# A change to a kernel

A Trainium2 kernel in raw Bass. Each change is traced through the code before it is run; then its result is given, and at the end why.

## The inputs

From the reference program:

~~~python
kernel_name = 'mk_gnn_resnorm_d4_gnn_r16_ef6dd1'
~~~

The reference program's inputs, by name, type and shape:

~~~text
x: float32 [6250, 32]
src: int32 [100000]
dst: int32 [100000]
edge_attr_3: float32 [100000, 3]
node_vec1: float32 [6250, 1]
L0_gnn_stn1_w: float32 [125, 1, 64]
L0_gnn_stn1_b: float32 [64]
L0_gnn_stn2_w: float32 [125, 64, 64]
L0_gnn_stn2_b: float32 [64]
L0_gnn_stn3_w: float32 [64, 64]
L0_gnn_stn3_b: float32 [64]
L0_gnn_stn4_w: float32 [64, 3]
L0_gnn_stn4_b: float32 [3]
L0_gnn_conv_w: float32 [125, 32, 32]
L0_gnn_conv_b: float32 [32]
L1_gnn_W1: float32 [32, 36]
L1_gnn_a_src1: float32 [6, 6]
L1_gnn_a_dst1: float32 [6, 6]
L1_gnn_b1: float32 [36]
L1_gnn_W2: float32 [36, 36]
L1_gnn_a_src2: float32 [6, 6]
L1_gnn_a_dst2: float32 [6, 6]
L1_gnn_b2: float32 [36]
L1_gnn_W3: float32 [36, 192]
L1_gnn_a_src3: float32 [6, 32]
L1_gnn_a_dst3: float32 [6, 32]
L1_gnn_b3: float32 [32]
L2_gnn_W1: float32 [33, 64]
L2_gnn_b1: float32 [64]
L2_gnn_W2: float32 [64, 32]
L2_gnn_b2: float32 [32]
~~~

## The kernel

This version passes the check below. Parts that the changes do not touch are left out, as marked.

~~~python
import concourse.bass as bass
from concourse import mybir
from contextlib import ExitStack
F32 = mybir.dt.float32
I32 = mybir.dt.int32
BF16 = mybir.dt.bfloat16
F16 = mybir.dt.float16
ALU = mybir.AluOpType
ACT = mybir.ActivationFunctionType
AXX = mybir.AxisListType.X
RMAX = bass.bass_isa.ReduceOp.max
RADD = bass.bass_isa.ReduceOp.add
BIG = 3.0e38
P = 128
def gnn_stack_kernel(nc, t, out, stop=None):
    N, FX = t["x"].shape
    E = t["src"].shape[0]
    NT = 7 * -(-N // (7 * P))
    TB = 7
    NB = NT // TB
    NP = NT * P
    PAD = NP - 1
    J = 56 * -(-E // (56 * P))
    EP = J * P
    LASTP, LASTC = E // J, E % J
    CH = 28
    CC = 14
    KD, D3 = 5, 3
    K3 = KD ** D3
    K3P = (KD - 1) * KD * KD
    H1 = t["L0_gnn_stn1_w"].shape[2]
    NH, NC = t["L1_gnn_a_src1"].shape
    HC = NH * NC
    HW = NH + HC
    HW3 = NH + NH * HC
    HID = t["L2_gnn_W1"].shape[1]
    FG = FX + 1
    ST = 14
    SW = J // ST
    UN = 4
    QR, QK = 112, 7
    SEVEN = 7
    DMP = EP + 1
    PITCH = 25 * 256
    HALF = NP // 2
# ... lines 46 to 51 stand in the diff
    def sem(name):
        if name not in sems:
            sems[name] = ctx.enter_context(nc.semaphore(name))
        return sems[name]
    class Counted:
        def __init__(self, name):
            self.sem, self.base = sem(name), 0
    def counted(name):
        if name not in counts:
            counts[name] = Counted(name)
        return counts[name]
    uid, n_sweeps = [0], [0]
    def sb(st, name, shape, dt=F32, side=None):
        uid[0] += 1
        return st.enter_context(nc.sbuf_tensor(f"{name}_{uid[0]}", shape, dt, side=side))
    def ps(st, name, shape, dt=F32):
        uid[0] += 1
        return st.enter_context(nc.psum_tensor(f"{name}_{uid[0]}", shape, dt))
    def dram(name, shape):
        return nc.dram_tensor(name, shape, F32, kind="Internal").ap()
    def edges_of(d, w):
        return d[0:EP, :].rearrange("(p j) w -> p j w", p=P)
    def nodes_of(d):
        return d.rearrange("(t p) w -> p t w", p=P)
    with ctx:
        sorted1 = dram("sorted1", [EP, 8])
        run_basis = dram("run_basis", [EP + 1, K3])
        run_stn2 = dram("run_stn2", [EP + 1, H1])
        run_conv = dram("run_conv", [EP + 1, FX])
        run_gat = dram("run_gat", [EP + 1, HW + NH])
        run_gat3 = dram("run_gat3", [EP + 1, HW3 + NH])
        starts_t = dram("starts_t", [DMP + NP, 4])
        starts_h = dram("starts_h", [DMP + NP, NH])
        z_stn2 = dram("z_stn2", [NP * K3, H1])
        z_conv = dram("z_conv", [NP * K3P, 2 * FX])
        tab_t = dram("tab_t", [NP, 4])
        tab_gat = dram("tab_gat", [NP, HW])
        tab_h = dram("tab_h", [NP, NH])
        tab_gcn1 = dram("tab_gcn1", [NP, FG])
        tab_gcn2 = dram("tab_gcn2", [NP, FX])
        adj = nc.dram_tensor("adj", [SPARE + EP, 1], F16, kind="Internal").ap()
        adj_rows = adj[0:NP * PITCH, :].rearrange("(t p d) o -> p t (d o)", p=P, d=PITCH)
        dve_step, act_step, pe_step, pool_step = (sem(n) for n in ("dve_step", "act_step", "pe_step", "pool_step"))
        keep_all = ctx
        ident = sb(keep_all, "ident", [P, P])
        upper = sb(keep_all, "upper", [P, P])
        strict = sb(keep_all, "strict", [P, P])
        ones = sb(keep_all, "ones", [P, P])
        lane = sb(keep_all, "lane", [P, 1])
        iota = sb(keep_all, "iota", [P, TB * P])
        xcur = sb(keep_all, "xcur", [P, NT, FX])
        deg_d = sb(keep_all, "deg_d", [P, NT])
        end_d = sb(keep_all, "end_d", [P, NT], I32)
        start_d = sb(keep_all, "start_d", [P, NT], I32)
        src_d = sb(keep_all, "src_d", [P, J], I32)
        keep_d = sb(keep_all, "keep_d", [P, J])
        open_d = sb(keep_all, "open_d", [P, 1])
        head_d = sb(keep_all, "head_d", [P, 1], I32)
        ex_dst = sb(keep_all, "ex_dst", [P, 1])
        ex_cnt = sb(keep_all, "ex_cnt", [P, 1])
        ex_src = sb(keep_all, "ex_src", [P, 1], I32)
        weights = {}
        for name in ("L0_gnn_stn3_w", "L0_gnn_stn4_w", "L1_gnn_W1", "L1_gnn_W2", "L1_gnn_W3", "L2_gnn_W1", "L2_gnn_W2"):
            weights[name] = (t[name], sb(keep_all, name, list(t[name].shape)))
        w1 = t["L0_gnn_stn1_w"].rearrange("k i o -> k (i o)")
        weights["L0_gnn_stn1_w"] = (w1, sb(keep_all, "stn1_w", [K3, H1]))
        W3H = NH // 2 * HC
        w3rows = t["L1_gnn_W3"].rearrange("i (h o) -> h i o", h=NH)
        w3a = sb(keep_all, "w3a", [W3H, FX])
        w3b = sb(keep_all, "w3b", [W3H, FX])
        bcast = {}
        for name in ("L0_gnn_stn1_b", "L0_gnn_stn2_b", "L0_gnn_stn3_b", "L0_gnn_stn4_b", "L0_gnn_conv_b",
                     "L1_gnn_b1", "L1_gnn_b2", "L1_gnn_b3", "L2_gnn_b1", "L2_gnn_b2",
                     "L1_gnn_a_src1", "L1_gnn_a_dst1", "L1_gnn_a_src2", "L1_gnn_a_dst2", "L1_gnn_a_src3", "L1_gnn_a_dst3"):
            a = t[name]
            if len(a.shape) == 2:
                a = a.rearrange("h c -> (h c)")
            bcast[name] = (a, sb(keep_all, name, [P, a.shape[0]]))
        def W(name):
            return weights[name][1]
# ... lines 132 to 135 left out
        def stage_load(payload, key_d, dst_i, zeros, negs, zero16):
# ... lines 137 to 141 left out
            with ExitStack() as st, nc.Block() as block:
# ... lines 143 to 146 left out
                c = counted("edge_load")
# ... lines 148 to 237 left out
        def load_constants(q, zeros, negs, zero16):
            c = counted("const_load")
# ... lines 240 to 265 left out
        def stage_rank(payload, dest, deg, zeros, negs, zero16):
# ... lines 267 to 269 left out
            with ExitStack() as st, nc.Block() as block:
# ... lines 271 to 280 left out
                first = [sb(st, f"first{b}", [P, ST, NT]) for b in range(2)]
# ... lines 282 to 284 left out
                counted_ = sb(st, "counted", [P, ST, NT])
# ... lines 286 to 296 left out
                c = [counted(f"scattered{b}") for b in range(2)]
# ... lines 298 to 305 left out
                def _(v):
# ... lines 307 to 326 left out
                    def make(b, step):
                        v.tensor_copy(keys.unsqueeze(3), digits[:, :, :, bass.ds(step, 1)]).then_inc(dve_step, 1)
# ... lines 329 to 337 left out
                    def split(b):
                        v.tensor_copy(parts[b][:, 0, :, :], first[b][:, :, :]).then_inc(dve_step, 1)
                        v.wait_ge(dve_step, 1)
                        v.sem_inc(dve_step, -1)
                        v.tensor_tensor(rest[:, :, :], first[b][:, :, :], parts[b][:, 0, :, :], ALU.subtract).then_inc(dve_step, 1)
# ... lines 343 to 381 left out
                    v.tensor_tensor(first[0][:, 0, :], run[:, :], cell(found, 0), ALU.add).then_inc(dve_step, 1)
                    v.wait_ge(dve_step, 1)
                    v.sem_inc(dve_step, -1)
                    for s_ in range(1, ST):
                        v.tensor_tensor(first[0][:, s_, :], first[0][:, s_ - 1, :], counted_[:, s_ - 1, :], ALU.add).then_inc(dve_step, 1)
# ... lines 387 to 391 left out
                    with v.Fori(0, steps) as it:
                        for b in range(2):
# ... lines 394 to 396 left out
                            v.tensor_tensor(halves(first[1 - b]), wide(table), halves(first[b]), ALU.add).then_inc(dve_step, 1)
# ... lines 398 to 411 left out
                            v.tensor_copy(rows[b][:, :, :].unsqueeze(2),
                                          payload[:, :, :].rearrange("p (s i) w -> p s i w", s=ST)[:, :, bass.ds(it * 2 + b, 1), :])
# ... lines 414 to 443 left out
                def _(pe):
# ... lines 445 to 476 left out
                    with pe.Fori(0, steps):
                        for b in range(2):
# ... lines 479 to 484 left out
                            for n, (lo, hi) in enumerate(units):
# ... lines 486 to 501 left out
                def _(g):
                    with g.Fori(0, steps):
                        for b in range(2):
                            g.wait_ge(sem(f"ranked{b}"), 1)
                            g.sem_inc(sem(f"ranked{b}"), -1)
                            for k in range(ST):
                                g.indirect_dma_start(out=dest, out_offset=bass.IndirectOffsetOnAxis(ap=at[b][:, k:k + 1], axis=0),
                                                     in_=rows[b][:, k, :], in_offset=None).then_inc(c[b].sem, 16)
                @block.sync
                def _(sp):
# ... lines 512 to 521 left out
                    sp.wait_ge(counted("const_load").sem, counted("const_load").base)
# ... lines 523 to 580 left out
        def stage_order(key, next_head_src, next_is_int, keep, open_, head):
            with ExitStack() as st, nc.Block() as block:
# ... lines 583 to 585 left out
                c = counted("order_load")
# ... lines 587 to 618 left out
        def summed_sweep(gathers, ch, width, produce, dest, keep, tail, decay_in_psum=False, pool=None, pairs=None):
            steps = J // ch // 2
            with ExitStack() as st, nc.Block() as block:
# ... lines 622 to 625 left out
                c = [counted(f"gathered{b}_{n_sweeps[0] // 3}") for b in range(2)]
                n_sweeps[0] += bool(gathers)
                cs = [counted(f"stored{b}") for b in range(2)]
# ... lines 629 to 632 left out
                def _(g):
                    if gathers:
                        with g.Fori(0, steps):
                            for b in range(2):
                                g.wait_ge(sem(f"indices_staged{b}"), 1)
                                g.sem_inc(sem(f"indices_staged{b}"), -1)
                                for k in range(ch):
                                    for n, (table, _, bufs, view) in enumerate(gathers):
                                        g.indirect_dma_start(
                                            out=view(bufs[b], k), out_offset=None, in_=table,
                                            in_offset=bass.IndirectOffsetOnAxis(ap=at[n][b][:, k:k + 1], axis=0)
# ... lines 644 to 651 left out
                def _(sp):
# ... lines 653 to 656 left out
                    with sp.Fori(0, steps) as it:
                        for b in range(2):
                            sp.wait_ge(sem(f"chunk_done{b}"), 1)
                            sp.sem_inc(sem(f"chunk_done{b}"), -1)
                            sp.dma_start(edges_of(dest, width)[:, bass.ds(it * (2 * ch) + b * ch, ch), :],
# ... lines 662 to 668 left out
                def _(a):
                    def stage(b, col):
                        for n, (_, idx, _, _) in enumerate(gathers):
                            last = a.copy(at[n][b][:, :], idx[:, bass.ds(col, ch)])
# ... lines 673 to 676 left out
                    def spread_keep(col):
                        a.copy(decay[:, :, 1:ch], keep[:, bass.ds(col + 1, ch - 1)].unsqueeze(1).to_broadcast([P, width, ch - 1])).then_inc(act_step, 1)
# ... lines 679 to 718 left out
                def _(v):
# ... lines 720 to 726 left out
                    with v.Fori(0, steps) as it:
                        for b in range(2):
# ... lines 729 to 739 left out
                            v.scalar_tensor_tensor(sums[b][:, :, 0], tail[:, :], keep[:, bass.ds(col, 1)], sums[b][:, :, 0],
# ... lines 741 to 762 left out
        def stage_ends(run, ends_i, open_, got, tail_rhs, tails):
# ... lines 764 to 766 left out
            with ExitStack() as st, nc.Block() as block:
# ... lines 768 to 770 left out
                c = counted("ends_gathered")
                @block.gpsimd
                def _(g):
                    for k in range(NT):
                        g.indirect_dma_start(out=got[:, k, :], out_offset=None, in_=run,
                                             in_offset=bass.IndirectOffsetOnAxis(ap=ends_i[:, k:k + 1], axis=0)).then_inc(c.sem, 16)
                @block.vector
                def _(v):
# ... lines 779 to 781 left out
                    with v.Fori(0, NB) as it:
# ... lines 783 to 791 left out
                        v.tensor_copy(tails[:, bass.ds(it * TB, TB), :], acc[:, :, 0:FT]).then_inc(dve_step, 1)
# ... lines 793 to 806 left out
        def stage_linear(arr, parts, width, res):
            stride = P if width <= P else 2 * P
            n_acc = 2 if width <= P else 1
            with ExitStack() as st, nc.Block() as block:
                turned = [[sb(st, f"turned{n}{b}", [hi - lo, TB, P]) for b in range(2)] for n, (lo, hi, _) in enumerate(parts)]
# ... lines 812 to 815 left out
                def _(pe):
                    def product(it):
# ... lines 818 to 822 left out
                        for k in range(TB):
                            for n, (_, _, w) in enumerate(parts):
# ... lines 825 to 827 left out
                    for i, (it, n) in enumerate(items):
# ... lines 829 to 839 left out
                def _(a):
                    for i, (it, n) in enumerate(items):
# ... lines 842 to 872 left out
        def copy_out(pairs):
            with nc.Block() as block:
                c = counted("copied_out")
# ... lines 876 to 881 left out
        def stage_pairs(payload, at_a, val_a):
            with ExitStack() as st, nc.Block() as block:
# ... lines 884 to 891 left out
                base = sb(st, "base", [P, 1])
                spare_i = sb(st, "spare_i", [P, J], I32)
                dump_i = sb(st, "dump_i", [P, J], I32)
                c = counted("prev_load")
                @block.sync
                def _(sp):
                    sp.wait_ge(sem("prev_cleared"), 1)
                    sp.sem_inc(sem("prev_cleared"), -1)
                    with nc.allow_non_contiguous_dma(reason="two values per partition"):
                        sp.dma_start(prev[1:P, :], sorted1[J - 1:EP - 1, 0:2][0::J, :]).then_inc(c.sem, 16)
                    sp.wait_ge(c.sem, c.base + 16)
                    sp.sem_inc(sem("prev_in"), 1)
                c.base += 16
                @block.vector
                def _(v):
                    v.memset(prev[:, :], -1.0).then_inc(sem("prev_cleared"), 1)
                    v.memset(same[:, 0:1], 0.0)
                    v.memset(unit[:, :], 1.0)
                    v.memset(dump_i[:, :], SPARE)
                    v.tensor_scalar(base[:, :], lane[:, :], float(J), None, ALU.mult)
                    v.tensor_copy(key_i[:, :], payload[:, :, 1])
                    v.tensor_tensor(near[:, 1:J], payload[:, 1:J, 1], payload[:, 0:J - 1, 1], ALU.is_equal)
                    v.tensor_tensor(same[:, 1:J], payload[:, 1:J, 0], payload[:, 0:J - 1, 0], ALU.is_equal).then_inc(dve_step, 1)
                    v.wait_ge(dve_step, 1)
                    v.sem_inc(dve_step, -1)
                    v.tensor_tensor(same[:, 1:J], same[:, 1:J], near[:, 1:J], ALU.mult)
                    v.tensor_scalar(low_i[:, :], key_i[:, :], 255, None, ALU.bitwise_and)
                    v.tensor_scalar(key_i[:, :], key_i[:, :], 8, None, ALU.logical_shift_right)
                    v.tensor_scalar(run[:, :], iota[:, 0:J], base[:, 0:1], None, ALU.add).then_inc(dve_step, 1)
                    v.wait_ge(dve_step, 1)
                    v.sem_inc(dve_step, -1)
                    v.tensor_copy(spare_i[:, :], run[:, :])
                    v.tensor_copy(near[:, :], key_i[:, :]).then_inc(dve_step, 1)
                    v.wait_ge(dve_step, 1)
                    v.sem_inc(dve_step, -1)
                    v.tensor_tensor(dump_i[:, :], dump_i[:, :], spare_i[:, :], ALU.bitwise_or)
                    v.tensor_tensor_scan(run[:, :], same[:, :], unit[:, :], 0.0, ALU.mult, ALU.add).then_inc(dve_step, 1)
                    v.wait_ge(dve_step, 1)
                    v.sem_inc(dve_step, -1)
                    v.tensor_copy(val_a[:, :], run[:, :])
                    v.scalar_tensor_tensor(near[:, :], payload[:, :, 0], float(PITCH // 256), near[:, :], ALU.mult, ALU.add).then_inc(dve_step, 1)
                    v.wait_ge(dve_step, 1)
                    v.sem_inc(dve_step, -1)
                    v.tensor_copy(key_i[:, :], near[:, :])
                    v.memset(unit[:, :], 0.0)
                    v.memset(run[:, 0:1], 1.0).then_inc(dve_step, 1)
                    v.wait_ge(dve_step, 1)
                    v.sem_inc(dve_step, -1)
                    v.tensor_tensor_scan(run[:, 1:J], same[:, 1:J], unit[:, 1:J], 1.0, ALU.mult, ALU.add)
                    v.tensor_scalar(at_a[:, :], key_i[:, :], 8, None, ALU.logical_shift_left).then_inc(dve_step, 1)
                    v.wait_ge(dve_step, 1)
                    v.sem_inc(dve_step, -1)
                    v.tensor_tensor(at_a[:, :], at_a[:, :], low_i[:, :], ALU.bitwise_or)
                    v.tensor_reduce(ex_cnt[:, :], run[:, :], AXX, ALU.add)
                    v.tensor_copy(ex_dst[:, :], payload[:, 0, 1:2])
                    v.tensor_copy(ex_src[:, :], payload[:, 0, 0:1])
                    v.wait_ge(sem("prev_in"), 1)
                    v.sem_inc(sem("prev_in"), -1)
                    v.tensor_tensor(prev[:, :], prev[:, :], payload[:, 0, 0:2], ALU.is_equal).then_inc(dve_step, 1)
                    v.wait_ge(dve_step, 1)
                    v.sem_inc(dve_step, -1)
                    v.tensor_tensor(cont[:, :], prev[:, 0:1], prev[:, 1:2], ALU.mult).then_inc(dve_step, 1)
                    v.wait_ge(dve_step, 1)
                    v.sem_inc(dve_step, -1)
                    v.tensor_tensor(ex_cnt[:, :], ex_cnt[:, :], cont[:, :], ALU.mult)
                    v.tensor_scalar(near[:, :], run[:, :], cont[:, 0:1], None, ALU.mult)
                    v.memset(unit[:, J - 1:J], 0.0)
                    v.tensor_copy(unit[:, 0:J - 1], same[:, 1:J]).then_inc(dve_step, 1)
                    v.wait_ge(dve_step, 1)
                    v.sem_inc(dve_step, -1)
                    v.tensor_tensor(near[:, :], near[:, :], unit[:, :], ALU.max).then_inc(dve_step, 1)
                    v.wait_ge(dve_step, 1)
                    v.sem_inc(dve_step, -1)
                    v.tensor_scalar(run[:, :], near[:, :], -1.0, None, ALU.add)
                    v.tensor_scalar(same[:, :], near[:, :], -1.0, None, ALU.mult).then_inc(dve_step, 1)
                    v.wait_ge(dve_step, 1)
                    v.sem_inc(dve_step, -1)
                    v.tensor_copy(key_i[:, :], run[:, :])
                    v.tensor_copy(low_i[:, :], same[:, :]).then_inc(dve_step, 1)
                    v.wait_ge(dve_step, 1)
                    v.sem_inc(dve_step, -1)
                    v.tensor_tensor(at_a[:, :], at_a[:, :], key_i[:, :], ALU.bitwise_and)
                    v.tensor_tensor(low_i[:, :], low_i[:, :], dump_i[:, :], ALU.bitwise_and).then_inc(dve_step, 1)
                    v.wait_ge(dve_step, 1)
                    v.sem_inc(dve_step, -1)
                    v.tensor_tensor(at_a[:, :], at_a[:, :], low_i[:, :], ALU.bitwise_or).then_inc(dve_step, 1)
# ... lines 978 to 987 stand in the diff
                self.extra = sb(st, "extra", [P, NP], F16)
                self.tile_in = [counted(f"tile_in{b}") for b in range(RING)]
                self.tile_used, self.hop_no = sem("tile_used"), 0
            def fetch(self, sp, n):
                half, t_ = divmod(n % (2 * NT), NT)
                if n >= RING:
                    sp.wait_ge(self.tile_used, n - RING + 1)
                sp.dma_start(self.ring[n % RING][:, :], adj_rows[:, t_, half * HALF:(half + 1) * HALF]).then_inc(self.tile_in[n % RING].sem, 16)
            def begin(self):
                with ExitStack() as st, nc.Block() as block:
                    wide = sb(st, "wide", [P, NP])
                    @block.sync
                    def _(sp):
                        for n in range(RING):
                            self.fetch(sp, n)
                    @block.gpsimd
                    def _(g):
                        g.iota(wide[:, :], pattern=[[1, NP]], base=0, channel_multiplier=0,
                               allow_small_or_imprecise_dtypes=True).then_inc(sem("wide_set"), 1)
                    @block.vector
                    def _(v):
                        v.wait_ge(sem("wide_set"), 1)
                        v.tensor_scalar(self.extra[:, :], wide[:, :], ex_dst[:, 0:1], ex_cnt[:, 0:1], ALU.is_equal, ALU.mult).then_inc(dve_step, 1)
                        v.wait_ge(dve_step, 1)
                        v.sem_inc(dve_step, -1)
            def hop(self, rows, tab, got, last):
                w = rows.shape[2]
                hop_no, n0 = self.hop_no, self.hop_no * 2 * NT
                self.hop_no += 1
                cut = NT // 2
                per = 512 // w
                groups = [(0, per), (per, cut), (cut, cut + per), (cut + per, NT)]
                with ExitStack() as st, nc.Block() as block:
                    parts = sb(st, "parts", [P, NT, 3, w], BF16)
                    left = sb(st, "left", [P, NT, w])
                    own = sb(st, "own", [P, w])
                    own_left = sb(st, "own_left", [P, w])
                    own_parts = sb(st, "own_parts", [P, 3, w], BF16)
                    fold = sb(st, "fold", [P, 3, w])
                    turned = sb(st, "turned_sums", [3 * w, NP])
                    acc = ps(st, "acc", [P, HB, 512])
                    back = ps(st, "back", [P, 512])
                    c = counted("rows_out")
                    ce = counted("extra_rows")
                    full, emptied_v, emptied_a = (counted(n) for n in ("bank_full", "bank_emptied_v", "bank_emptied_a"))
                    split, folded, group_in = (counted(n) for n in ("rows_split", "group_folded", "group_out"))
                    @block.sync
                    def _(sp):
                        sp.dma_start(nodes_of(tab), rows[:, :, :]).then_inc(c.sem, 16)
                        for n in range(n0 + RING, n0 + 2 * NT + (0 if last else RING)):
                            self.fetch(sp, n)
                    @block.gpsimd
                    def _(g):
                        g.wait_ge(c.sem, c.base + 16)
                        g.indirect_dma_start(out=own[:, :], out_offset=None, in_=tab,
                                             in_offset=bass.IndirectOffsetOnAxis(ap=ex_src[:, 0:1], axis=0)).then_inc(ce.sem, 16)
                    @block.vector
                    def _(v):
                        for n, (lo, hi) in enumerate(((0, cut), (cut, NT))):
                            v.tensor_copy(parts[:, lo:hi, 0, :], rows[:, lo:hi, :]).then_inc(dve_step, 1)
                            v.wait_ge(dve_step, 1)
                            v.sem_inc(dve_step, -1)
                            v.tensor_tensor(left[:, lo:hi, :], rows[:, lo:hi, :], parts[:, lo:hi, 0, :], ALU.subtract).then_inc(dve_step, 1)
                            v.wait_ge(dve_step, 1)
                            v.sem_inc(dve_step, -1)
                            v.tensor_copy(parts[:, lo:hi, 1, :], left[:, lo:hi, :]).then_inc(dve_step, 1)
                            v.wait_ge(dve_step, 1)
                            v.sem_inc(dve_step, -1)
                            v.tensor_tensor(left[:, lo:hi, :], left[:, lo:hi, :], parts[:, lo:hi, 1, :], ALU.subtract).then_inc(dve_step, 1)
                            v.wait_ge(dve_step, 1)
                            v.sem_inc(dve_step, -1)
                            v.tensor_copy(parts[:, lo:hi, 2, :], left[:, lo:hi, :]).then_inc(split.sem, 1)
                        for k in range(3):
                            v.tensor_scalar(own_left[:, 0:1], lane[:, :], -float(k * w), None, ALU.add).then_inc(dve_step, 1)
                            v.wait_ge(dve_step, 1)
                            v.sem_inc(dve_step, -1)
                            v.tensor_scalar(fold[:, k, :], iota[:, 0:w], own_left[:, 0:1], None, ALU.is_equal).then_inc(dve_step, 1)
                            v.wait_ge(dve_step, 1)
                            v.sem_inc(dve_step, -1)
                        v.tensor_tensor(fold[:, 0, :], fold[:, 0, :], fold[:, 1, :], ALU.add).then_inc(dve_step, 1)
# ... lines 1068 to 1089 left out
                        def group_back(n, psum):
                            lo, hi = groups[n]
# ... lines 1092 to 1108 left out
                    def _(pe):
                        nv, na = (HB + 1) // 2, HB // 2
                        def fold_group(n, psum):
                            lo, hi = groups[n]
# ... lines 1113 to 1226 left out
        def stage_expand(tab, starts, keep, head, spread):
            w = tab.shape[1]
            with nc.Block() as block:
                c, cl = counted("starts_sent"), counted("starts_loaded")
                base = c.base
                @block.gpsimd
                def _(g):
                    g.indirect_dma_start(out=spread[:, 0, :], out_offset=None, in_=tab,
                                         in_offset=bass.IndirectOffsetOnAxis(ap=head[:, 0:1], axis=0)).then_inc(c.sem, 16)
# ... lines 1236 to 1256 left out
        def spline_setup(pseudo, w8, units, starts, dst_f):
            with ExitStack() as st:
# ... lines 1259 to 1262 left out
                def f(v):
# ... lines 1264 to 1298 left out
                    for d, s in enumerate((KD * KD, KD, 1)):
# ... lines 1300 to 1310 left out
        class PairTable:
            def __init__(self, st, arr, kin, w_dram, fo, z):
# ... lines 1313 to 1323 left out
                self.stored = [counted(f"z_stored{a}") for a in range(self.n_blocks)]
# ... lines 1325 to 1334 left out
            def tensor(self, pe):
                for n, (lo, hi) in enumerate(self.turns):
# ... lines 1337 to 1345 left out
                with pe.Fori(0, self.tiles):
                    pe.wait_ge(sem("pair_cell_ready"), 1)
                    pe.sem_inc(sem("pair_cell_ready"), -1)
                    for plane in range(KD):
# ... lines 1350 to 1352 left out
                        for n, (lo, hi) in enumerate(self.pieces):
# ... lines 1354 to 1359 left out
            def next_cell(self, a, tile):
                a.copy(self.cell[:, :], self.flat[:, bass.ds(tile * self.nodes, self.nodes)]).then_inc(act_step, 1)
# ... lines 1362 to 1364 left out
            def scalar_begin(self, a):
                for n, (lo, hi) in enumerate(self.turns):
# ... lines 1367 to 1376 left out
            def scalar(self, a, tile, first, end, more):
                for plane in range(first, end):
# ... lines 1379 to 1385 left out
                    for slot in range(2):
                        if 0 <= plane - slot < self.n_blocks:
                            for n, (lo, hi) in enumerate(self.pieces):
# ... lines 1389 to 1394 left out
                    if plane > 0:
                        lo = (plane - 1) * KD * KD
                        a.dma_start(self.zv[:, bass.ds(tile, 1), lo:lo + KD * KD, :],
                                    self.blocks[plane - 1][:, :, :, :].rearrange("p u s o -> p u (s o)").unsqueeze(1)
                                    ).then_inc(self.stored[plane - 1].sem, 16)
                if end == KD and more:
# ... lines 1401 to 1404 left out
        class SplineTable:
            def __init__(self, st, arr, kin, w_dram, fo, z, paired):
# ... lines 1407 to 1420 left out
                self.stored = [counted(f"z_stored{a}") for a in range(self.n_blocks)]
# ... lines 1422 to 1424 left out
            def sync(self, sp):
                for plane in range(KD):
                    for n, (lo, hi) in enumerate(self.pieces):
# ... lines 1428 to 1433 left out
            def tensor(self, pe):
# ... lines 1435 to 1438 left out
                with pe.Fori(0, NB):
# ... lines 1440 to 1449 left out
                    for k in range(TB):
                        for plane in range(KD):
# ... lines 1452 to 1454 left out
                            for n, (lo, hi) in enumerate(self.pieces):
# ... lines 1456 to 1465 left out
            def drain(self, put, k, plane, slot, first, step):
                for n, (lo, hi) in list(enumerate(self.pieces))[first::step]:
# ... lines 1468 to 1485 left out
            def scalar(self, a):
                with a.Fori(0, NB) as it:
                    a.copy(self.tiles[:, :, :, :], self.arr[:, bass.ds(it * TB, TB), :].unsqueeze(2).to_broadcast([P, TB, 2, self.kin])).then_inc(act_step, 1)
# ... lines 1489 to 1500 left out
                    for k in range(TB):
                        for plane in range(KD):
# ... lines 1503 to 1521 left out
                            if full >= 0:
# ... lines 1523 to 1525 left out
                                first = full * KD * KD
                                a.dma_start(self.zv[:, bass.ds(it * TB + k, 1), first:first + KD * KD, :],
# ... lines 1528 to 1531 left out
        def stage_targets(tt, key, pseudo, spread, deg, pool):
# ... lines 1533 to 1536 left out
            with ExitStack() as st, nc.Block() as block:
# ... lines 1538 to 1557 left out
                def _(v):
# ... lines 1559 to 1583 left out
                    def make(b, col):
                        v.tensor_copy(keys, digits[:, :, bass.ds(col, CH)]).then_inc(dve_step, 1)
# ... lines 1586 to 1594 left out
                    def pick(b, col):
# ... lines 1596 to 1606 left out
                        v.tensor_reduce(moved[:, bass.ds(col, CH), :], prod[:, :, :, :], AXX, ALU.add).then_inc(dve_step, 1)
# ... lines 1608 to 1687 left out
        def stage_spline_sweep(z, fo, starts, w8, keep, run, tail, ch, table=None):
            with ExitStack() as st:
# ... lines 1690 to 1697 left out
                def produce(v, b, col, sums):
                    if paired:
                        pair = [ring[b][:, :, u, :, :] for u in (0, 1, KD, KD + 1)]
                        first = [(n, 1) for n in (0, 2, 4, 6)]
                    else:
                        pair = [ring[b][:, :, n, m * KD:m * KD + 2, :] for n in range(2) for m in range(2)]
                        first = [(n + 4 * m, 2) for n in range(2) for m in range(2)]
                    v.tensor_copy(wgt8, w8[:, bass.ds(col, ch), :]).then_inc(dve_step, 1)
# ... lines 1706 to 1708 left out
                    for n, (w0, step) in enumerate(first):
# ... lines 1710 to 1742 left out
        def stage_attention(al_d, ch, width, val_of, run, tail, tmax, neg):
# ... lines 1744 to 1746 left out
            with ExitStack() as st, nc.Block() as block:
# ... lines 1748 to 1757 left out
                first = sb(st, "first", [P, NH])
# ... lines 1759 to 1761 left out
                c = [counted(f"gathered{b}_{n_sweeps[0] // 3}") for b in range(2)]
                n_sweeps[0] += 1
                cs = [counted(f"stored{b}") for b in range(2)]
                base = [k.base for k in c]
                sbase = [k.base for k in cs]
                c_st, c_ld = counted("starts_sent"), counted("starts_loaded")
                per = 16 * ch
                @block.gpsimd
                def _(g):
                    g.indirect_dma_start(out=spread[:, 0, :], out_offset=None, in_=tab_h,
                                         in_offset=bass.IndirectOffsetOnAxis(ap=head_d[:, 0:1], axis=0)).then_inc(c_st.sem, 16)
                    with g.Fori(0, steps):
                        for b in range(2):
                            g.wait_ge(sem(f"indices_staged{b}"), 1)
                            g.sem_inc(sem(f"indices_staged{b}"), -1)
                            for k in range(ch):
                                g.indirect_dma_start(out=ring[b][:, k, :], out_offset=None, in_=tab_gat,
                                                     in_offset=bass.IndirectOffsetOnAxis(ap=at[b][:, k:k + 1], axis=0)
                                                     ).then_inc(c[b].sem, 16)
                @block.sync
                def _(sp):
# ... lines 1783 to 1788 left out
                    with sp.Fori(0, steps) as it:
                        for b in range(2):
                            sp.wait_ge(sem(f"chunk_done{b}"), 1)
                            sp.sem_inc(sem(f"chunk_done{b}"), -1)
                            sp.dma_start(edges_of(run, n_sums + NH)[:, bass.ds(it * (2 * ch) + b * ch, ch), :],
# ... lines 1794 to 1800 left out
                def _(a):
                    def stage(b, col):
                        a.copy(at[b][:, :], src_d[:, bass.ds(col, ch)]).then_inc(act_step, 1)
# ... lines 1804 to 1806 left out
                    def head(b):
# ... lines 1808 to 1810 left out
                        a.activation(first[:, :], arg[:, 0, :, 0], ACT.Exp).then_inc(act_step, 1)
# ... lines 1812 to 1854 left out
                def _(v):
# ... lines 1856 to 1872 left out
                    with v.Fori(0, steps) as it:
                        for b in range(2):
                            col = it * (2 * ch) + b * ch
                            cut = neg[:, bass.ds(col, ch)]
# ... lines 1877 to 1883 left out
                            v.tensor_tensor(logit[:, :, :], ring[b][:, :, 0:NH], spread[:, bass.ds(col + 1, ch), :], ALU.add).then_inc(dve_step, 1)
# ... lines 1885 to 1907 left out
                            v.tensor_tensor(fix[:, :, :], carry, first[:, :].unsqueeze(2).to_broadcast([P, NH, per_head]), ALU.mult)
# ... lines 1909 to 1938 left out
        def stage_stn_relay(run, ends_i, start_i, open_, tail, rdeg, tt):
            F = run.shape[1]
            with ExitStack() as st, nc.Block() as block:
# ... lines 1942 to 1952 left out
                c = [counted(f"ends_in{it}") for it in range(NB)]
                c_st, c_tab = counted("starts_sent"), counted("copied_out")
                @block.gpsimd
                def _(g):
                    for k in range(NT):
                        g.indirect_dma_start(out=got[:, k, :], out_offset=None, in_=run,
                                             in_offset=bass.IndirectOffsetOnAxis(ap=ends_i[:, k:k + 1], axis=0)).then_inc(c[k // TB].sem, 16)
                    for it in range(NB):
                        g.wait_ge(sem("heads_for_pool"), 1)
                        g.sem_inc(sem("heads_for_pool"), -1)
                        for k in range(it * TB, (it + 1) * TB):
                            g.indirect_dma_start(out=starts_t, out_offset=bass.IndirectOffsetOnAxis(ap=start_i[:, k:k + 1], axis=0),
                                                 in_=tt[:, k, :], in_offset=None).then_inc(c_st.sem, 16)
# ... lines 1966 to 2100 left out
        def stage_conv_relay(run, ends_i, open_, tail, rdeg, vals, al_d, e_self):
            F = run.shape[1]
            with ExitStack() as st, nc.Block() as block:
# ... lines 2104 to 2115 left out
                c = [counted(f"ends_in{it}") for it in range(NB)]
                c_st, c_tab = counted("starts_sent"), counted("copied_out")
                @block.gpsimd
                def _(g):
                    for k in range(NT):
                        g.indirect_dma_start(out=got[:, k, :], out_offset=None, in_=run,
                                             in_offset=bass.IndirectOffsetOnAxis(ap=ends_i[:, k:k + 1], axis=0)).then_inc(c[k // TB].sem, 16)
                    for it in range(NB):
                        g.wait_ge(sem("heads_for_pool"), 1)
                        g.sem_inc(sem("heads_for_pool"), -1)
                        for k in range(it * TB, (it + 1) * TB):
                            g.indirect_dma_start(out=starts_h, out_offset=bass.IndirectOffsetOnAxis(ap=start_d[:, k:k + 1], axis=0),
                                                 in_=al_d[:, k, :], in_offset=None).then_inc(c_st.sem, 16)
# ... lines 2129 to 2241 left out
        def stage_relay(layer, run, tail, tmax, vals, al_d, e_self, got, res):
# ... lines 2243 to 2252 left out
            with ExitStack() as st, nc.Block() as block:
# ... lines 2254 to 2266 left out
                turned = [sb(st, f"turned{n}", [hi - lo, TB, P]) for n, (lo, hi, _) in enumerate(parts)]
# ... lines 2268 to 2275 left out
                c = [counted(f"ends_in{it}") for it in range(NB)]
                c_st, c_tab = counted("starts_sent"), counted("copied_out")
                @block.gpsimd
                def _(g):
                    for k in range(NT):
                        g.indirect_dma_start(out=got[:, k, :], out_offset=None, in_=run,
                                             in_offset=bass.IndirectOffsetOnAxis(ap=end_d[:, k:k + 1], axis=0)).then_inc(c[k // TB].sem, 16)
                    if not last:
                        for it in range(NB):
                            g.wait_ge(sem("heads_for_pool"), 1)
                            g.sem_inc(sem("heads_for_pool"), -1)
                            for k in range(it * TB, (it + 1) * TB):
                                g.indirect_dma_start(out=starts_h, out_offset=bass.IndirectOffsetOnAxis(ap=start_d[:, k:k + 1], axis=0),
                                                     in_=al_d[:, k, :], in_offset=None).then_inc(c_st.sem, 16)
# ... lines 2290 to 2302 left out
                def _(pe):
# ... lines 2304 to 2319 left out
                    for it in range(NB):
# ... lines 2321 to 2331 left out
                        for k in range(TB):
                            for n, (_, _, w) in enumerate(parts):
# ... lines 2334 to 2339 left out
                def _(a):
# ... lines 2341 to 2360 left out
                    for it in range(NB):
# ... lines 2362 to 2366 left out
                        for n, (lo, hi, _) in enumerate(parts):
# ... lines 2368 to 2495 left out
        def program():
            pair_scope = ExitStack()
            at_a = sb(pair_scope, "at_a", [P, J], I32, "right")
            val_a = sb(pair_scope, "val_a", [P, J], F16, "right")
# ... lines 2500 to 2506 left out
            with ExitStack() as lay0:
# ... lines 2508 to 2515 left out
                with ExitStack() as srt:
# ... lines 2517 to 2529 left out
                    stage_pairs(payload, at_a, val_a)
# ... lines 2531 to 2555 left out
                with ExitStack() as st:
                    tail = sb(st, "tail", [P, K3])
                    with ExitStack() as s2:
# ... lines 2559 to 2563 left out
                        def produce(v, b, col, sums):
                            v.tensor_scalar(pos[:, :, :], pseudo[:, bass.ds(col, CH), :].rearrange("p j d -> p d j"), float(KD - 1), None, ALU.mult).then_inc(dve_step, 1)
# ... lines 2566 to 2592 left out
                        summed_sweep([], CH, K3, produce, run_basis, keep_s, tail, True,
                                     lambda g: scatter_pairs(g, at_a, val_a, 0, J // 2))
# ... lines 2595 to 2615 left out
                with ExitStack() as st:
                    spread = sb(st, "spread", [P, J + 1, 4])
                    stage_expand(tab_t, starts_t, keep_s, head_s, spread)
                    stage_targets(tt, dst_s[:, :], pseudo, spread, deg_d, lambda g: scatter_pairs(g, at_a, val_a, J // 2, J))
# ... lines 2620 to 2725 left out
            with ExitStack() as lay2:
# ... lines 2727 to 2729 left out
                with nc.Block() as block:
                    c = counted("vec_load")
# ... lines 2732 to 2876 left out
~~~

## The check

Each version is built for the chip and then run in the instruction-level simulator with its race detector on. The run must end, and the outputs must be finite and agree with the reference within bounds. A version can fail by a data race, a semaphore race, a deadlock, NaN or inf, wrong values, a read of memory that it has not written, or a refusal by the build. The simulator fills memory that was never written with NaN and refuses most reads of bytes that still belong to an earlier tile.

## Change 1, to the kernel above

~~~diff
--- before.py
+++ after.py
@@ -46,6 +46,7 @@
     HB = 7
     HW_B = HALF // HB
     RING = 14
+    AT_ONCE = 4
     SPARE = -(-NP * PITCH // (1 << 17)) * (1 << 17)
     ctx = ExitStack()
     sems, counts = {}, {}
@@ -978,10 +979,17 @@
                     v.wait_ge(dve_step, 1)
                     v.sem_inc(dve_step, -1)
         def scatter_pairs(g, at_a, val_a, first, end):
-            for k in range(first, end):
-                g.indirect_dma_start(out=adj, out_offset=bass.IndirectOffsetOnAxis(ap=at_a[:, k:k + 1], axis=0),
-                                     in_=val_a[:, k:k + 1], in_offset=None).then_inc(sem("pairs_sent"), 16)
-            g.wait_ge(sem("pairs_sent"), 16 * end)
+            sent = [counted(f"pairs_sent{n}") for n in range(3)]
+            groups = [(k, min(k + AT_ONCE, end)) for k in range(first, end, AT_ONCE)]
+            for n, (lo, hi) in enumerate(groups):
+                if n >= 2:
+                    g.wait_ge(sent[(n - 2) % 3].sem, sent[(n - 2) % 3].base)
+                for k in range(lo, hi):
+                    g.indirect_dma_start(out=adj, out_offset=bass.IndirectOffsetOnAxis(ap=at_a[:, k:k + 1], axis=0),
+                                         in_=val_a[:, k:k + 1], in_offset=None).then_inc(sent[n % 3].sem, 16)
+                sent[n % 3].base += 16 * (hi - lo)
+            for k in sent:
+                g.wait_ge(k.sem, k.base)
         class Adjacency:
             def __init__(self, st):
                 self.ring = [sb(st, f"tile{b}", [P, HALF], F16) for b in range(RING)]
~~~

### Trace

1. The diff, hunk by hunk.
 - Hunk 1 adds a Python integer `AT_ONCE = 4` among the constants of `gnn_stack_kernel`. No memory is touched.
 - Hunk 2 rewrites `scatter_pairs`. The one semaphore `pairs_sent` becomes three `Counted` objects, `pairs_sent0` to `pairs_sent2`.
 - The column range `first..end` is cut into groups of four. Waits are added before the groups from n = 2 on.
 - The single final wait becomes three.
 - The DMA operands `adj`, `at_a[:, k:k + 1]` and `val_a[:, k:k + 1]` are unchanged.

2. Names and scope. `AT_ONCE` is assigned in the enclosing function before `scatter_pairs` is called. `counted(name)` builds a `Counted` through `sem(name)`, which enters the semaphore on `ctx`, and it caches the object in `counts`. Both calls therefore get the same three objects. The loop variable in `for k in sent` only rebinds a finished column index. The names resolve.

3. Coverage of columns. The two calls are `scatter_pairs(g, at_a, val_a, 0, J // 2)` and `scatter_pairs(g, at_a, val_a, J // 2, J)`. J is `56 * ceil(E / 7168)`, so J // 2 is 28m and each call has 7m groups of exactly four. With m = 14 (J = 784, as an example) the first call runs k = 0..391 in 98 groups: (0,4), (4,8), ..., (388,392). The second starts at 392 and ends with (780,784). No column is dropped or sent twice, and `min(k + AT_ONCE, end)` would cover a ragged end. All indices stay below J, the width of `at_a` and `val_a`.

4. First trips of call one, all bases 0.
 - n = 0: no wait; four DMAs of 16 on sem 0; base0 = 64.
 - n = 1: no wait; sem 1; base1 = 64.
 - n = 2: waits on `sent[0]` at 64, then four DMAs on sem 2; base2 = 64.
 - n = 3: waits on `sent[1]` at 64, then issues on sem 0; base0 = 128.
 - n = 4: waits on `sent[2]` at 64, then issues on sem 1; base1 = 128.
 - n = 5: waits on `sent[0]` at 128, the total of groups 0 and 3.
 Question: does any wait ask for an increment not yet issued? The base used belongs to group n-2, which stands earlier on the same Pool queue, and the DMAs themselves wait for nothing that Pool must do later. No wait can hang on its own stream.

5. Semaphore race question: can a wait be met by increments of a later group? The Trainium skill's DMA page warns that two DMAs in flight on one semaphore make an intermediate value ambiguous. Group n reuses the semaphore of group n-3. Group n-3 was waited for in full at trip n-1, by `sent[(n - 3) % 3]` with its then base. So when group n issues, its semaphore stands exactly at the old base with nothing outstanding. During the wait for group n-2, the in-flight groups are n-2 and n-1, on different semaphores. Within one group four DMAs share a semaphore, but the wait asks for the sum of all 64 increments, so no partial value passes it. This closes on the modulus 3 against the lag 2.

6. Middle and last trips, with 98 groups. At n = 50 the wait is on sem 48 % 3 = 0, at the base after groups 0, 3, ..., 48: 17 groups, 17 * 64 = 1088. Group 50 then goes on sem 2, whose last group 47 was waited for at n = 49. At n = 97 the wait is for group 95 on sem 2; groups 96 (sem 0) and 97 (sem 1) remain. Semaphores 0 and 1 hold 33 groups each, 2112, and sem 2 holds 32, 2048. The closing loop waits for 2112, 2112 and 2048. Every DMA of the call is covered.

7. Second call. n restarts at 0, but the bases do not. Group 0 issues on sem 0 with base 2112 and takes it to 2176. Is the unguarded start at n = 0 and n = 1 safe? The closing loop of call one on the same Pool stream drained all three semaphores, so nothing is outstanding. At n = 2 the wait is 2176 on sem 0, which only this call's group 0 can complete. No printed line clears or decrements these semaphores, so the running total is right.

8. When the base is advanced. In `stage_pairs` the base is bumped after the body, by `c.base += 16`; here it moves inside the Pool callback. `wait_ge` takes the Python integer at that moment, so each wait has its own value. Can a `Fori` break this? The lambda is called from left-out lines (644 to 651 and inside `stage_targets`). The old body used the absolute `16 * end` over a fixed range, which also supposes one execution. The printed lines show no repetition; the call sites themselves are not shown.

9. Readers of the old name. `pairs_sent` is gone. Among the printed lines only the old body named it; `Adjacency.begin` and `fetch` do not wait on it. Its absence leaves no printed orphan wait. Left-out lines might name it, and the verdict does not rest on them.

10. Data races on `adj`. Previously no wait in `scatter_pairs` stood between the scatters; now at most eight are in flight, plus extra order. `dump_i` sends unwanted entries to addresses carrying `SPARE | run`, distinct by edge position, and run ends go to their own cells. Values and addresses are those from before. Every ordering the old final wait gave to later reads by `self.fetch` is given again by three waits that together cover all increments, still before the block ends on Pool. `val_a` and `at_a` sit in `pair_scope` and are only read here.

11. Deadlock against other engines. The added waits stall Pool on its own DMAs alone. In the printed `summed_sweep` the gather list is `[]` for the first call, so the gather loop has no trips there. A slower Pool holds nobody in a cycle, since its DMAs need no step from another engine.

12. Build limits. Two more semaphores are held than before, against the 256 on the core by the Trainium skill's overview, of which some are reserved. The full count of names cannot be formed from the printed lines. The largest value falls to about a third of the former 16 * J. There are no new operands and no SBUF growth.

13. Weighing. No fault was found in the group arithmetic, the rotation, the carried bases or the drain. The riskiest new point is a semaphore being reused by group n while group n-3 is outstanding; the wait at trip n-1, `g.wait_ge(sent[(n - 2) % 3].sem, sent[(n - 2) % 3].base)`, closes it. What remains is the unseen call sites and the semaphore total. The forecast is a pass.

Verdict before the run: it passes the check (chance of passing: 93 in 100).

### Result

The version passed the check. It also gave the right result on a Trainium2 chip.

## Why change 1 passed

A near version failed with a semaphore race:

~~~text
SemaphoreRace: Pool (I-1451) waits for semaphore $148 pairs_sent >= 16, which can be met by Pool (I-1433) (incremented it to 16) and also by Pool (I-1448) (incremented it to 96): on hardware the wait may pass after either.
~~~

From that version to this one:

~~~diff
--- before.py
+++ after.py
@@ -47,5 +47,5 @@
     HW_B = HALF // HB
     RING = 14
-    UNDER_WAY = 6
+    AT_ONCE = 4
     SPARE = -(-NP * PITCH // (1 << 17)) * (1 << 17)
     ctx = ExitStack()
@@ -980,10 +980,15 @@
                     v.sem_inc(dve_step, -1)
         def scatter_pairs(g, at_a, val_a, first, end):
-            for k in range(first, end):
-                if k >= first + UNDER_WAY:
-                    g.wait_ge(sem("pairs_sent"), 16 * (k - UNDER_WAY + 1))
-                g.indirect_dma_start(out=adj, out_offset=bass.IndirectOffsetOnAxis(ap=at_a[:, k:k + 1], axis=0),
-                                     in_=val_a[:, k:k + 1], in_offset=None).then_inc(sem("pairs_sent"), 16)
-            g.wait_ge(sem("pairs_sent"), 16 * end)
+            sent = [counted(f"pairs_sent{n}") for n in range(3)]
+            groups = [(k, min(k + AT_ONCE, end)) for k in range(first, end, AT_ONCE)]
+            for n, (lo, hi) in enumerate(groups):
+                if n >= 2:
+                    g.wait_ge(sent[(n - 2) % 3].sem, sent[(n - 2) % 3].base)
+                for k in range(lo, hi):
+                    g.indirect_dma_start(out=adj, out_offset=bass.IndirectOffsetOnAxis(ap=at_a[:, k:k + 1], axis=0),
+                                         in_=val_a[:, k:k + 1], in_offset=None).then_inc(sent[n % 3].sem, 16)
+                sent[n % 3].base += 16 * (hi - lo)
+            for k in sent:
+                g.wait_ge(k.sem, k.base)
         class Adjacency:
             def __init__(self, st):
~~~

The risk is throttling: a wait placed in the middle of a stream of DMAs that all increment semaphores. The near version did this with one semaphore and six transfers under way. Before the seventh, it waited for `16 * (k - UNDER_WAY + 1)`, which is 16 at k = 6 when `first` is 0. The message shows that wait (I-1451) could be met by I-1433, which took `pairs_sent` to 16, or by I-1448, which took it to 96, that is 6 * 16. Six DMAs finish in no fixed order, so 16 does not identify the first.

This version rotates three semaphores with a lag of two. Group n-3 was waited for at trip n-1, so `sent[n % 3]` has nothing outstanding when group n reuses it. `sent[(n - 2) % 3].base` is then the sum of every increment issued on that semaphore, and only the complete set reaches it. The closing `for k in sent` drains all three, and the kept bases carry into the second call.

The rule comes from the message, and the DMA page agrees: an intermediate value of a semaphore shared by DMAs in flight does not say which data landed. The passing kernel before the change also shared one semaphore, but its only wait in `scatter_pairs`, for `16 * end`, asked for the total.

The trace in hindsight. The forecast was right. Step 5 decided it: reuse of a semaphore by group n comes after the full wait on group n-3, and each wait asks for all 64 increments of its group. The recounts hold: 98 groups at J = 784, 17 * 64 = 1088 at n = 50, and drains of 2112, 2112 and 2048. Steps 8, 9 and 12 left open the unseen call sites, any left-out use of the old name and the semaphore total; the passing build and run settle them for this kernel in the checker, and the chip run gave the right result.

To carry over. When waits are added to limit the DMAs in flight, check that each wait's value is the total of everything issued so far on that semaphore; if not, rotate semaphores so that a semaphore is reused only after its last group was waited for in full.
